# A change to a kernel

A Trainium2 kernel in raw Bass. Each change is traced through the code before it is run; then its result is given, and at the end why.

## The inputs

From the reference program:

~~~python
kernel_name = 'mk_gps_d1_gnn_r8_3b8bc5'
~~~

The reference program's inputs, by name, type and shape:

~~~text
x: float32 [1250, 512]
src: int32 [20000]
dst: int32 [20000]
edge_type_2: int32 [20000]
L0_gnn_basis1: float32 [30, 512, 512]
L0_gnn_att1: float32 [2, 30]
L0_gnn_gate_w1: float32 [2, 512, 1]
L0_gnn_root1: float32 [512, 512]
L0_gnn_bias1: float32 [512]
L0_gnn_basis2: float32 [30, 512, 512]
L0_gnn_att2: float32 [2, 30]
L0_gnn_gate_w2: float32 [2, 512, 1]
L0_gnn_root2: float32 [512, 512]
L0_gnn_bias2: float32 [512]
L0_mix_ln1_g: float32 [2, 512]
L0_mix_ln1_b: float32 [2, 512]
L0_mix_ln2_g: float32 [2, 512]
L0_mix_ln2_b: float32 [2, 512]
L0_mix_Wq: float32 [2, 512, 512]
L0_mix_bq: float32 [2, 512]
L0_mix_Wk: float32 [2, 512, 512]
L0_mix_bk: float32 [2, 512]
L0_mix_Wv: float32 [2, 512, 512]
L0_mix_bv: float32 [2, 512]
L0_mix_Wo: float32 [2, 512, 512]
L0_mix_bo: float32 [2, 512]
L0_mix_proj: float32 [2, 256, 64]
L0_mix_W1: float32 [2, 512, 2048]
L0_mix_b1: float32 [2, 2048]
L0_mix_W2: float32 [2, 2048, 512]
L0_mix_b2: float32 [2, 512]
L0_ffn_Wq: float32 [512, 1024]
L0_ffn_bq: float32 [1024]
L0_ffn_keys: float32 [8, 2, 256, 64]
L0_ffn_w_down: float32 [65536, 512]
L0_ffn_w_up: float32 [65536, 512]
~~~

## The kernel

This version passes the check below. Parts that the changes do not touch are left out, as marked.

~~~python
from contextlib import ExitStack
import concourse.bass as bass
from concourse import mybir
F32 = mybir.dt.float32
I32 = mybir.dt.int32
U32 = mybir.dt.uint32
ALU = mybir.AluOpType
ACT = mybir.ActivationFunctionType
AX = mybir.AxisListType.X
ds = bass.ds
NODES, DIM, EDGES = 1250, 512, 20000
P = 125
TILES = NODES // P
PAIRS = TILES // 2
PT = 2 * P
KC = DIM // 128
BASES, RELS = 30, 2
HEADS, HD, FEATS = 8, 64, 256
# ... lines 19 to 21 left out
GROUPS = EDGES // P
CELLS = RELS * NODES * NODES
COLT = RELS * TILES
NORM = HD ** -0.25
EPS_K = 1e-4
EPS_LN = 1e-5
PKH, NKEYS, TOPK, HALF = 8, 256, 8, 64
SLOTS = PKH * TOPK
RING = 16
ROUNDS = SLOTS // RING
DRING = 8
HOLD = 8
MAGIC = float(0x5F3759DF)
def build(nc, a, out):
    with ExitStack() as ctx:
        def sb(name, shape, dt=F32):
            return ctx.enter_context(nc.sbuf_tensor(name, shape, dt))
        def sem(name):
            return ctx.enter_context(nc.semaphore(name))
        def dram(name, shape, dt=F32):
            return nc.dram_tensor(name, shape, dt, kind="Internal").ap()
        adj = dram("adj", [CELLS + 128, 1])
# ... lines 44 to 50 stand in the diff
        h = sb("h", [P, TILES, DIM])
        ident = sb("ident", [128, 128])
        ones = sb("ones", [HEADS, P])
        zeros = sb("zeros", [128, 128])
        headsel = sb("headsel", [128, KC, HEADS])
        att_b = sb("att_b", [128, 2, RELS * BASES])
        wreg = sb("wreg", [128, 4, 4 * DIM])
        projbd = sb("projbd", [128, 2 * FEATS])
        biasb = sb("biasb", [P, 2, DIM])
        cols = sb("cols", [128, 64])
        big = sb("big", [128, 20480])
        qv = sb("qv", [128, 10200])
        stage = sb("stage", [128, 5120])
        ctx_flat = sb("ctx_flat", [128, 2 * HEADS * (HD + 1)])
        ctx_sb = ctx_flat[:, :].rearrange("p (u d) -> p u d", u=2 * HEADS)
        st6 = sb("st6", [P, TILES, 6])
        mv = sb("mv", [P, TILES, 2])
        rs = sb("rs", [P, 4, TILES])
        small = sb("small", [P, 408])
        psum = [ctx.enter_context(nc.psum_tensor(f"bank{i}", [128, 512], F32)) for i in range(8)]
        def view(region, at, shape, parts=128):
            n = 1
            for s in shape:
                n *= s
            v = region[0:parts, at:at + n]
            if len(shape) == 2:
                v = v.rearrange("p (a b) -> p a b", a=shape[0])
            if len(shape) == 3:
                v = v.rearrange("p (a b c) -> p a b c", a=shape[0], b=shape[1])
            return v
# ... lines 81 to 96 left out
        kdash = view(big, 0, [TILES, HEADS * FEATS], P)
# ... lines 98 to 108 left out
        w1_sb = view(big, 0, [KC, HID])
        w2_sb = view(big, 8192, [HC, DIM])
        act_t = view(big, 16384, [HH, PT])
        wrel = qv[:, 0:8192].rearrange("p (l r k) -> p l r k", l=2, r=2)
        zrel = view(big, 0, [COLT, DIM], P)
        xroot = view(big, 10240, [TILES, DIM], P)
        x1 = view(big, 15360, [TILES, DIM], P)
        wflat = wreg[:, :, :].rearrange("p a b -> p (a b)")
        slab = wflat[0:P, 0:5000].rearrange("p (s c r) -> p s c r", s=2, c=COLT)
        root_sb = wflat[:, 5120:7168].rearrange("p (k n) -> p k n", k=KC)
# ... lines 119 to 121 left out
        keybd = wflat[:, 4096:8192].rearrange("p (h n) -> p h n", h=PKH)
        wqf = wflat[:, 0:4096].rearrange("p (k n) -> p k n", k=KC)
        diags = view(stage, 2024, [DRING, P], P)
        res_p = view(stage, 3024, [2, DIM], P)
        ring = [region[0:P, at + DIM * n:at + DIM * n + DIM] for region, at, count in ((qv, 5592, 9), (ctx_flat, 0, 2), (stage, 4048, 2), (big, 18384, 3))
# ... lines 127 to 147 left out
        slots = qv[0:P, 5056:5120].bitcast(I32)
# ... lines 149 to 151 left out
        vals = view(qv, 5256, [SLOTS], P)
        idx_dn = qv[0:P, 5320:5336].bitcast(I32)
        idx_up = qv[0:P, 5336:5352].bitcast(I32)
        dots = view(qv, 5352, [RING], P)
        wts = view(qv, 5368, [RING], P)
        iota8 = view(qv, 5384, [TOPK], P)
        iota8_u = qv[0:P, 5392:5400].bitcast(I32)
        s_xin = sem("x_loaded")
        s_const = sem("constants_made")
        s_edge = sem("edges_loaded")
        s_cell = sem("cells_step")
        s_cellp = sem("cells_transposed")
        s_cellsb = sem("cells_t_copied")
        s_cellw = sem("cells_t_written")
        s_cellb = sem("cells_broadcast")
        s_code = sem("edge_code_made")
        s_idx = sem("edge_index_made")
        s_adjz = sem("adjacency_zeroed")
        s_stg = sem("group_index_staged")
        s_adj = sem("group_added")
        s_ln = sem("ln0_step")
# ... lines 173 to 188 stand in the diff
        g_cnt = sb("g_cnt", [P, 1])
        tick = sb("tick", [1, 12 + 2 + 4 * SLOTS // HOLD])
        holds = [0, 0]
        def hold_dve():
            holds[0] = (holds[0] + 1) % 12
            nc.vector.memset(tick[:, holds[0]:holds[0] + 1], 0.0)
        def hold_pool():
            holds[1] += 1
            return nc.gpsimd.tensor_tensor(tick[:, 11 + holds[1]:12 + holds[1]], ones[0:1, 0:1], ones[0:1, 0:1], ALU.add)
        def rsqrt(dve, s, n, src, c0, w, row=0):
            v, y, t = (rs[:, k, c0:c0 + w] for k in (1, row, 2))
            yi, vi = y.bitcast(I32), v.bitcast(I32)
            nc.vector.tensor_scalar(v, src, EPS_LN, None, ALU.add).then_inc(s, 1)
            dve.wait_ge(s, n + 1)
            nc.vector.tensor_scalar(yi, vi, -0.5, MAGIC, ALU.mult, ALU.add).then_inc(s, 1)
            n += 2
            for _ in range(4):
                dve.wait_ge(s, n)
                nc.vector.tensor_tensor(t, y, y, ALU.mult).then_inc(s, 1)
                dve.wait_ge(s, n + 1)
                nc.vector.tensor_tensor(t, t, v, ALU.mult).then_inc(s, 1)
                dve.wait_ge(s, n + 2)
                nc.vector.tensor_scalar(t, t, -0.5, 1.5, ALU.mult, ALU.add).then_inc(s, 1)
                dve.wait_ge(s, n + 3)
                nc.vector.tensor_tensor(y, y, t, ALU.mult).then_inc(s, 1)
                n += 4
            return n
        RSQ = 18
        LN0_DONE = 3 * TILES + RSQ
        def setup_pool():
            nc.gpsimd.memset(ident[:, :], 0.0).then_inc(s_const, 1)
            nc.gpsimd.memset(ones[:, :], 1.0).then_inc(s_const, 1)
            nc.gpsimd.memset(zeros[:, :], 0.0).then_inc(s_const, 1)
            nc.gpsimd.memset(headsel[:, :, :], 0.0).then_inc(s_const, 1)
            nc.gpsimd.memset(wmask, 257.0).then_inc(s_const, 1)
            nc.gpsimd.memset(zbuf, 0.0).then_inc(s_const, 1)
            nc.gpsimd.iota(trash.bitcast(I32), pattern=[[0, GROUPS]], base=CELLS, channel_multiplier=1).then_inc(s_const, 1)
            nc.gpsimd.wait_ge(s_const, 7)
            nc.gpsimd.affine_select(out=ident[:, :], in_=ident[:, :], compare_op=ALU.not_equal, fill=1.0, base=0,
                                    pattern=[[-1, 128]], channel_multiplier=1).then_inc(s_const, 1)
            nc.gpsimd.affine_select(out=wmask, in_=wmask, compare_op=ALU.is_gt, fill=1.0, base=0,
                                    pattern=[[-1, P]], channel_multiplier=1).then_inc(s_const, 1)
            nc.gpsimd.wait_ge(s_const, 9)
            for c in range(KC):
                for s in range(2):
                    nc.gpsimd.memset(headsel[64 * s:64 * s + 64, c, 2 * c + s:2 * c + s + 1], 1.0).then_inc(s_const, 1)
        CONSTS = 9 + 2 * KC
        def adjacency_pool(pool):
            pool.wait_ge(s_idx, 4)
            pool.wait_ge(s_adjz, 5 * 16)
            def add_group(g):
                nc.gpsimd.tensor_copy(g_idx[:, :], e_idx[:, ds(g, 1)]).then_inc(s_stg, 1)
                nc.gpsimd.tensor_copy(g_cnt[:, :], e_cnt[:, ds(g, 1)]).then_inc(s_stg, 1)
                pool.wait_ge(s_stg, g * 2 + 2)
                hold_pool()
                nc.gpsimd.indirect_dma_start(
                    out=adj, out_offset=bass.IndirectOffsetOnAxis(ap=g_idx[:, :], axis=0), in_=g_cnt[:, :],
                    in_offset=None, bounds_check=CELLS + 127, oob_is_err=True, compute_op=ALU.add).then_inc(s_adj, 16)
            add_group(0)
            with pool.Fori(1, GROUPS) as g:
                pool.wait_ge(s_adj, g * 16)
                add_group(g)
        def setup_sp(sp):
            sp.dma_start(h[:, :, :], tok(a["x"])).then_inc(s_xin, 16)
            for n, name in enumerate(("src", "dst", "edge_type_2")):
# ... lines 254 to 269 stand in the diff
            dve.wait_ge(s_cell, 1)
            nc.vector.tensor_scalar(e_f[:, 2, :], e_f[:, 2, :], 0.0, float(NODES), ALU.not_equal, ALU.mult).then_inc(s_cell, 1)
            dve.wait_ge(s_cell, 2)
            nc.vector.tensor_tensor(e_f[:, 2, :], e_f[:, 2, :], e_f[:, 1, :], ALU.add).then_inc(s_cell, 1)
            dve.wait_ge(s_cell, 3)
            nc.vector.scalar_tensor_tensor(cell, e_f[:, 2, :], float(NODES), e_f[:, 0, :], ALU.mult, ALU.add).then_inc(s_cell, 1)
            dve.wait_ge(s_cellp, 1)
            nc.vector.tensor_copy(cell_ts[:, 0, :], psum[0][:, 0:P]).then_inc(s_cellsb, 1)
            nc.vector.tensor_copy(cell_ts[0:GROUPS - 128, 1, :], psum[0][0:GROUPS - 128, 128:128 + P]).then_inc(s_cellsb, 1)
            dve.wait_ge(s_xin, 16)
            for t in range(TILES):
                nc.vector.bn_stats(st6[:, t, :], h[:, t, :]).then_inc(s_ln, 1)
            dve.wait_ge(s_ln, TILES)
            for t in range(TILES):
                nc.vector.bn_aggr(mv[:, t, :], st6[:, t, :]).then_inc(s_ln, 1)
            dve.wait_ge(s_ln, 2 * TILES)
            rsqrt(dve, s_ln, 2 * TILES, mv[:, :, 1], 0, TILES)
# ... lines 287 to 297 stand in the diff
            nc.vector.tensor_copy(trash, trash.bitcast(I32)).then_inc(s_cell, 1)
            dve.wait_ge(s_cell, 6)
            nc.vector.tensor_tensor(trash, trash, cell, ALU.subtract).then_inc(s_idx, 1)
            dve.wait_ge(s_idx, 2)
            nc.vector.tensor_tensor(trash, trash, flag, ALU.mult).then_inc(s_idx, 1)
            dve.wait_ge(s_idx, 3)
            nc.vector.tensor_tensor(e_idx[:, :], trash, cell, ALU.add).then_inc(s_idx, 1)
        def setup_pe(pe):
            pe.wait_ge(s_const, CONSTS)
            pe.wait_ge(s_cell, 4)
            nc.tensor.transpose(psum[0][:, 0:P], cell[:, 0:128], ident[0:P, 0:P])
            nc.tensor.transpose(psum[0][0:GROUPS - 128, 128:128 + P], cell[:, 128:GROUPS], ident[0:P, 0:P]).then_inc(s_cellp, 1)
        ADDS = dict(w=13 * 16, pj=32, pjT=1, pjS=4, stat=1 + 2 * TILES + RSQ, z=TILES, yT_pe=KC * PAIRS, yT=KC * PAIRS, q_pe=KC * PAIRS,
                    sq=2 * KC * PAIRS, k=KC * PAIRS, k_pe=KC * PAIRS, v_pe=TILES, v=TILES, dg_pe=PAIRS, dg=PAIRS,
                    kd_pe=4 * TILES, kmx=4 * TILES, kd=4 * TILES, gmx=5, gmx_pe=2, kneg=1, kx=TILES, kf=TILES, ctx_pe=TILES, ctx=4,
                    qs=PAIRS, qd_pe=4 * TILES, qm=4 * TILES, qn=4 * TILES, qx=4 * TILES, qT_pe=4 * TILES, qT=4 * TILES, o_pe=TILES,
                    rd=2 * TILES, o=2 * TILES, oT_pe=TILES, oT=TILES, at_pe=TILES, hat=2 * TILES, mw=48, ln2=(4 + RSQ) * PAIRS,
                    z2=TILES, y2_pe=KC * PAIRS, y2=KC * PAIRS, f1_pe=HC * PAIRS, f1=HC * PAIRS, f2_pe=TILES, hf=2 * TILES)
        m = {name: sem("mix_" + name) for name in ADDS}
        s_comb = sem("bases_added")
# ... lines 318 to 341 stand in the diff
            sp.wait_ge(m["ctx"], l * ADDS["ctx"] + 4)
            sp.dma_start(w1_sb, a["L0_mix_W1"][l].rearrange("(k p) n -> p k n", p=128)).then_inc(m["mw"], 16)
            sp.dma_start(w2_sb, a["L0_mix_W2"][l].rearrange("(k p) n -> p k n", p=128)).then_inc(m["mw"], 16)
            sp.dma_start(b_2, a["L0_mix_b2"][l].partition_broadcast(P)).then_inc(m["mw"], 16)
        def bases_sp(sp, l=0):
            sp.wait_ge(m["hat"], 2 + 2 * TILES)
            sp.sem_inc(s_comb, 2 * BRING)
            with sp.Fori(0, PAIRS) as i:
                for n in range(BLOCKS):
                    gl, b = n // (BLOCKS // 2), n % (BLOCKS // 2)
                    sp.wait_ge(s_comb, i * (2 * BLOCKS) + 2 * n + 2)
                    sp.dma_start(wreg[:, n % BRING, :].rearrange("p (k n) -> p k n", k=KC),
                                 a[f"L0_gnn_basis{gl + 1}"][ds(i * (BLOCKS // 2) + b, 1), :, :].rearrange("o (k p) n -> p (o k) n", p=128)
                                 ).then_inc(s_basis[n % BRING], 16)
        def attn1_dve(dve, l):
            dve.wait_ge(m["pjT"], l * ADDS["pjT"] + 1)
            for s in range(2):
                rows = slice(64 * s, 64 * s + 64)
                nc.vector.memset(projbd[rows, FEATS * (1 - s):FEATS * (2 - s)], 0.0).then_inc(m["pjS"], 1)
                nc.vector.tensor_scalar(projbd[rows, FEATS * s:FEATS * s + FEATS], psum[7][rows, 0:FEATS], NORM, None,
                                        ALU.mult).then_inc(m["pjS"], 1)
            if l == 1:
# ... lines 364 to 370 stand in the diff
            dve.wait_ge(m["stat"], l * ADDS["stat"] + 1 + TILES)
            for t in range(TILES):
                nc.vector.bn_aggr(mv[:, t, :], st6[:, t, :]).then_inc(m["stat"], 1)
            dve.wait_ge(m["stat"], l * ADDS["stat"] + 1 + 2 * TILES)
            n = rsqrt(dve, m["stat"], l * ADDS["stat"] + 1 + 2 * TILES, mv[:, :, 1], 0, TILES)
            dve.wait_ge(m["stat"], n)
            dve.wait_ge(m["w"], l * ADDS["w"] + W_LOADS)
            if l == 0:
                dve.sem_inc(m["yT_pe"], KC)
            with dve.Fori(0, PAIRS) as i:
                dve.wait_ge(m["yT_pe"], l * ADDS["yT_pe"] + i * KC + KC)
                for j in range(2):
                    nc.vector.tensor_scalar(zst[:, j, :], sq1(h[:, ds(i * 2 + j, 1), :]), mv[:, ds(i * 2 + j, 1), 0:1].rearrange("p a b -> p (a b)"),
                                            rs[:, 0, ds(i * 2 + j, 1)], ALU.subtract, ALU.mult).then_inc(m["z"], 1)
                for c in range(KC):
                    dve.wait_ge(m["k_pe"], l * ADDS["k_pe"] + i * KC + c + 1)
                    nc.vector.tensor_scalar(k_t[:, c, :], psum[4 + c % 2][:, 0:PT], c_bk[:, c:c + 1], None, ALU.add).then_inc(m["k"], 1)
                for j in range(2):
                    dve.wait_ge(m["v_pe"], l * ADDS["v_pe"] + i * 2 + j + 1)
# ... lines 390 to 395 stand in the diff
                for n in range(8):
                    j, c = n // 4, n % 4
# ... lines 398 to 403 stand in the diff
            nc.vector.tensor_reduce(kmax_t, psum[0][0:HEADS, 0:P], AX, ALU.max).then_inc(m["gmx"], 1)
            dve.wait_ge(m["gmx"], l * ADDS["gmx"] + 2)
            nc.vector.tensor_scalar(kmax_d, ident[0:HEADS, 0:HEADS], kmax_t, None, ALU.mult).then_inc(m["gmx"], 1)
            dve.wait_ge(m["gmx_pe"], l * ADDS["gmx_pe"] + 2)
            nc.vector.tensor_copy(kmax_all, psum[1][0:P, 0:HEADS]).then_inc(m["gmx"], 1)
            dve.wait_ge(m["gmx"], l * ADDS["gmx"] + 4)
            dve.wait_ge(m["dg"], l * ADDS["dg"] + PAIRS)
            nc.vector.tensor_tensor(kneg, diag[:, :, 1, :], kmax_all.unsqueeze(1).to_broadcast([P, TILES, HEADS]), ALU.add).then_inc(m["gmx"], 1)
            dve.wait_ge(m["gmx"], l * ADDS["gmx"] + 5)
            nc.vector.tensor_scalar(kneg, kneg, -1.0, None, ALU.mult).then_inc(m["kneg"], 1)
        def attn1_pe(pe, l):
            pe.wait_ge(m["pj"], l * ADDS["pj"] + 32)
            if l == 0:
                pe.wait_ge(s_const, CONSTS)
            else:
                pe.wait_ge(g_sem[1]["out"], OUT_DONE)
            for k in range(2):
                mm = nc.tensor.transpose(psum[7][:, 128 * k:128 * k + 128], proj_st[:, k, :], ident[:, :])
            mm.then_inc(m["pjT"], 1)
            pe.wait_ge(m["w"], l * ADDS["w"] + W_LOADS)
            pe.wait_ge(m["pjS"], l * ADDS["pjS"] + 4)
            if l == 0:
                pe.sem_inc(m["dg"], 1)
            if l == 0:
                pe.sem_inc(m["sq"], 4)
            if l == 0:
                pe.sem_inc(m["k"], 2)
            if l == 0:
                pe.sem_inc(m["kd"], 2)
            with pe.Fori(0, PAIRS) as i:
                pe.wait_ge(m["z"], l * ADDS["z"] + i * 2 + 2)
                pe.wait_ge(m["dg"], l * ADDS["dg"] + i + 1)
                for c in range(KC):
                    for j in range(2):
# ... lines 438 to 441 left out
                for c in range(KC):
                    pe.wait_ge(m["sq"], l * ADDS["sq"] + i * KC * 2 + 2 * c + 1)
                    for k in range(KC):
                        mm = nc.tensor.matmul(psum[2 + c % 2][:, 0:PT], wreg[:, 0, 512 * k + 128 * c:512 * k + 128 * c + 128],
# ... lines 446 to 448 left out
                    for k in range(KC):
                        mm = nc.tensor.matmul(psum[4 + c % 2][:, 0:PT], wreg[:, 1, 512 * k + 128 * c:512 * k + 128 * c + 128],
                                              y_t[:, k, :], start=(k == 0), stop=(k == KC - 1))
                    mm.then_inc(m["k_pe"], 1)
                for j in range(2):
                    pe.wait_ge(m["kd"], l * ADDS["kd"] + i * 8 + j + 1)
                    for k in range(KC):
                        mm = nc.tensor.matmul(psum[6 + j][0:P, :], y_t[:, k, P * j:P * j + P], wreg[:, 2, 512 * k:512 * k + 512],
                                              start=(k == 0), stop=(k == KC - 1))
                    mm.then_inc(m["v_pe"], 1)
                pe.wait_ge(m["sq"], l * ADDS["sq"] + i * KC * 2 + 2 * KC + 4)
                for j in range(2):
                    for s in range(2):
                        for c in range(KC):
                            mm = nc.tensor.matmul(psum[0][0:P, 16 * j + 8 * s:16 * j + 8 * s + 8], sq[:, s, c, P * j:P * j + P],
                                                  headsel[:, c, :], start=(c == 0), stop=(c == KC - 1), skip_group_check=True)
                mm.then_inc(m["dg_pe"], 1)
                pe.wait_ge(m["v"], l * ADDS["v"] + i * 2 + 2)
                for n in range(8):
                    j, c = n // 4, n % 4
                    if n >= 2:
                        pe.wait_ge(m["kd"], l * ADDS["kd"] + i * 8 + n + 1)
                    nc.tensor.matmul(psum[6 + n % 2][0:P, :], k_t[:, c, P * j:P * j + P], projbd[:, :], start=True, stop=True).then_inc(m["kd_pe"], 1)
            pe.wait_ge(m["gmx"], l * ADDS["gmx"] + 1)
            pe.wait_ge(m["dg"], l * ADDS["dg"] + 1 + PAIRS)
            nc.tensor.transpose(psum[0][0:HEADS, 0:P], kmax_all, ident[0:P, 0:P]).then_inc(m["gmx_pe"], 1)
            pe.wait_ge(m["gmx"], l * ADDS["gmx"] + 3)
# ... lines 476 to 484 stand in the diff
                    nc.scalar.activation(y_t[:, c, :], psum[c // 2][:, 256 * (c % 2):256 * (c % 2) + PT], ACT.Identity,
                                         bias=c_b1[:, c:c + 1], scale=c_g1[:, c:c + 1]).then_inc(m["yT"], 1)
                for c in range(KC):
                    act.wait_ge(m["q_pe"], l * ADDS["q_pe"] + i * KC + c + 1)
                    nc.scalar.activation(q_t[:, c, ds(i * PT, PT)], psum[2 + c % 2][:, 0:PT], ACT.Identity,
                                         bias=c_bq[:, c:c + 1])
                    nc.scalar.activation(sq[:, 0, c, :], psum[2 + c % 2][:, 0:PT], ACT.Square, bias=c_bq[:, c:c + 1]).then_inc(m["sq"], 1)
                    act.wait_ge(m["k"], l * ADDS["k"] + i * KC + c + 3)
                    nc.scalar.activation(sq[:, 1, c, :], k_t[:, c, :], ACT.Square).then_inc(m["sq"], 1)
                for n in range(8):
                    j, c = n // 4, n % 4
                    act.wait_ge(m["kmx"], l * ADDS["kmx"] + i * 8 + n + 1)
                    nc.scalar.activation(sq1(kdash[:, ds(i * 2 + j, 1), 512 * c:512 * c + 512]), psum[6 + n % 2][0:P, :],
                                         ACT.Copy).then_inc(m["kd"], 1)
        def attn2_act(act, l):
            act.wait_ge(m["kneg"], l * ADDS["kneg"] + 1)
            act.wait_ge(m["kd"], l * ADDS["kd"] + 2 + 4 * TILES)
            if l == 0:
                act.sem_inc(m["ctx_pe"], 2)
            with act.Fori(0, PAIRS) as i:
                for j in range(2):
                    act.wait_ge(m["ctx_pe"], l * ADDS["ctx_pe"] + i * 2 + j + 1)
                    for hh in range(HEADS):
                        op = nc.scalar.activation(kfeat[:, j, FEATS * hh:FEATS * hh + FEATS],
                                                  sq1(kdash[:, ds(i * 2 + j, 1), FEATS * hh:FEATS * hh + FEATS]), ACT.Exp,
                                                  bias=sq1(kneg[:, ds(i * 2 + j, 1), hh:hh + 1]))
                    op.then_inc(m["kx"], 1)
        def attn2_dve(dve, l):
            with dve.Fori(0, PAIRS) as i:
# ... lines 514 to 519 left out
        def attn2_pe(pe, l):
            pe.wait_ge(m["gmx"], l * ADDS["gmx"] + 4)
            pe.wait_ge(m["sq"], l * ADDS["sq"] + 4 + 2 * KC * PAIRS)
            for b in range(4):
                nc.tensor.matmul(psum[b][:, 0:4 * (HD + 1)], zeros[:, :], wreg[:, 0, 0:4 * (HD + 1)], start=True, stop=False, skip_group_check=True)
            with pe.Fori(0, PAIRS) as i:
                for j in range(2):
                    pe.wait_ge(m["kf"], l * ADDS["kf"] + i * 2 + j + 1)
                    for u in range(2 * HEADS):
                        mm = nc.tensor.matmul(psum[u // 4][:, (HD + 1) * (u % 4):(HD + 1) * (u % 4 + 1)], kfeat[:, j, 128 * u:128 * u + 128],
                                              v_aug[:, ds(i * 2 + j, 1), u // 2, :].rearrange("p o d -> p (o d)"),
# ... lines 531 to 533 left out
        def attn3_dve(dve, l):
            dve.wait_ge(m["ctx_pe"], l * ADDS["ctx_pe"] + 2 + TILES)
            with dve.Fori(0, PAIRS) as i:
                nc.vector.tensor_copy(q_st, q_t[:, :, ds(i * PT, PT)]).then_inc(m["qs"], 1)
                def normalize(j):
                    dve.wait_ge(m["o_pe"], l * ADDS["o_pe"] + i * 2 + j + 1)
                    for b in range(2):
                        nc.vector.reciprocal(rden[:, j, 4 * b:4 * b + 4].unsqueeze(2),
                                             psum[4 + b][0:P, 0:4 * (HD + 1)].rearrange("p (h d) -> p h d", h=4)[:, :, HD:HD + 1]).then_inc(m["rd"], 1)
                    dve.wait_ge(m["rd"], l * ADDS["rd"] + i * 4 + 2 * j + 2)
                    for b in range(2):
                        nc.vector.tensor_tensor(o_sb[:, j, 256 * b:256 * b + 256].rearrange("p (h d) -> p h d", h=4),
                                                psum[4 + b][0:P, 0:4 * (HD + 1)].rearrange("p (h d) -> p h d", h=4)[:, :, 0:HD],
                                                rden[:, j, 4 * b:4 * b + 4].unsqueeze(2).to_broadcast([P, 4, HD]), ALU.mult).then_inc(m["o"], 1)
                def residual(j):
                    ht = sq1(h[:, ds(i * 2 + j, 1), :])
# ... lines 550 to 553 left out
                for n in range(STEPS + 1):
                    if n < STEPS:
# ... lines 556 to 559 left out
                        nc.vector.scalar_tensor_tensor(qneg[:, n % 2, :], qmax[:, n % 2, :], -1.0,
                                                       diag[:, ds(i * 2 + j, 1), 0, 2 * c:2 * c + 2].rearrange("p o s -> p (o s)"),
                                                       ALU.mult, ALU.subtract).then_inc(m["qn"], 1)
                    if n >= 1:
                        dve.wait_ge(m["qT_pe"], l * ADDS["qT_pe"] + i * STEPS + n + 2)
                        nc.vector.tensor_scalar(qfeat_t[:, (n - 1) % 2, :], psum[2 + (n - 1) % 2][:, 0:4 * P], EPS_K, None, ALU.add).then_inc(m["qT"], 1)
                    if n == 6:
                        normalize(0)
                residual(0)
                normalize(1)
                residual(1)
        def attn3_act(act, l):
            if l == 0:
                act.sem_inc(m["qT_pe"], 2)
            with act.Fori(0, PAIRS) as i:
                def turn(j):
                    act.wait_ge(m["oT_pe"], l * ADDS["oT_pe"] + i * 2 + j + 1)
                    nc.scalar.activation(o_t[:, j, :], psum[6][:, 0:4 * P], ACT.Copy).then_inc(m["oT"], 1)
                for n in range(STEPS):
                    act.wait_ge(m["qn"], l * ADDS["qn"] + i * STEPS + n + 1)
                    act.wait_ge(m["qT_pe"], l * ADDS["qT_pe"] + i * STEPS + n + 1)
                    for s in range(2):
                        op = nc.scalar.activation(qfeat[:, n % 2, FEATS * s:FEATS * s + FEATS], psum[n % 2][0:P, FEATS * s:FEATS * s + FEATS],
                                                  ACT.Exp, bias=qneg[:, n % 2, s:s + 1])
                    op.then_inc(m["qx"], 1)
                turn(0)
# ... lines 586 to 591 stand in the diff
                pe.sem_inc(m["qT"], 2)
            if l == 0:
                pe.sem_inc(m["o"], 2)
            if l == 0:
                pe.sem_inc(m["oT"], 1)
            if l == 0:
                pe.sem_inc(m["hat"], 2)
            with pe.Fori(0, PAIRS) as i:
                pe.wait_ge(m["qs"], l * ADDS["qs"] + i + 1)
                def out_proj(j):
                    pe.wait_ge(m["o"], l * ADDS["o"] + i * 4 + 2 * j + 4)
                    pe.wait_ge(m["oT"], l * ADDS["oT"] + i * 2 + j + 1)
                    for k in range(KC):
                        mm = nc.tensor.transpose(psum[6][:, P * k:P * k + P], o_sb[:, j, 128 * k:128 * k + 128], ident[0:P, 0:P])
                    mm.then_inc(m["oT_pe"], 1)
                def out_mm(j):
                    pe.wait_ge(m["oT"], l * ADDS["oT"] + i * 2 + j + 2)
                    pe.wait_ge(m["hat"], l * ADDS["hat"] + i * 4 + 2 * j + 1)
                    for k in range(KC):
                        mm = nc.tensor.matmul(psum[7][0:P, :], o_t[:, j, P * k:P * k + P], wreg[:, 3, 512 * k:512 * k + 512],
                                              start=(k == 0), stop=(k == KC - 1))
                    mm.then_inc(m["at_pe"], 1)
# ... lines 614 to 643 left out
        def ffn_z(dve, l, i, mean, rstd):
            dve.wait_ge(m["y2_pe"], l * ADDS["y2_pe"] + i * KC + KC)
            for j in range(2):
                nc.vector.tensor_scalar(zst[:, j, :], sq1(h[:, ds(i * 2 + j, 1), :]), mean[j], rstd[j],
                                        ALU.subtract, ALU.mult).then_inc(m["z2"], 1)
        def ffn_take(dve, l, i):
            for j in range(2):
                ht = sq1(h[:, ds(i * 2 + j, 1), :])
                dve.wait_ge(m["f2_pe"], l * ADDS["f2_pe"] + i * 2 + j + 1)
                nc.vector.tensor_tensor(ht, psum[5 + j][0:P, :], ht, ALU.add).then_inc(m["hf"], 1)
                dve.wait_ge(m["hf"], l * ADDS["hf"] + i * 4 + 2 * j + 3)
                nc.vector.tensor_tensor(ht, ht, b_2, ALU.add).then_inc(m["hf"], 1)
        def mlp_dve(dve):
# ... lines 657 to 663 left out
            with dve.Fori(0, PAIRS) as i:
                for j in range(2):
                    nc.vector.bn_stats(st6[:, j, :], sq1(h[:, ds(i * 2 + j, 1), :])).then_inc(m["ln2"], 1)
# ... lines 667 to 674 left out
                for n in range(BLOCKS):
# ... lines 676 to 678 left out
                    for r in range(RELS):
                        nc.vector.scalar_tensor_tensor(wrel[:, gl, r, :], wreg[:, n % BRING, :], att_b[:, gl, ds(i * (BLOCKS // 2) + (r * BASES + b), 1)],
                                                       wrel[:, gl, r, :], ALU.mult, ALU.add).then_inc(s_comb, 1)
                ffn_take(dve, 0, i)
            dve.wait_ge(m["hf"], 2 + 2 * TILES)
        def ffn_pe(pe, l, i):
# ... lines 685 to 691 left out
            pe.wait_ge(m["hf"], l * ADDS["hf"] + i * 4 + 2)
# ... lines 693 to 710 left out
        def mlp_pe(pe):
            mlp_start_pe(pe, 0)
            pe.sem_inc(m["f1"], 4)
            pe.sem_inc(m["hf"], 2)
            with pe.Fori(0, PAIRS) as i:
# ... lines 716 to 724 left out
        def mlp_act(act):
            with act.Fori(0, PAIRS) as i:
                ffn_act(act, 0, i)
        g_names = "w x xT_pe xT gt_pe gt z_pe z r agg out xin st".split()
        g_sem = [{n: sem(f"gcn{gl}_{n}") for n in g_names} for gl in range(2)]
        s_slab = [[sem(f"gcn{gl}_slab_{j}") for j in range(2)] for gl in range(2)]
        OUT_DONE = 4 + 2 * TILES
# ... lines 732 to 734 left out
        def gcn_sp(sp, gl):
            g = g_sem[gl]
            if gl == 0:
                sp.wait_ge(s_comb, COMB_DONE)
                sp.wait_ge(s_adj, 16 * GROUPS)
                sp.wait_ge(m["hf"], 2 + 2 * TILES)
                sp.wait_ge(s_xnw, 16)
            else:
                sp.wait_ge(g_sem[0]["r"], 2 + TILES)
                sp.wait_ge(g_sem[0]["agg"], 2 + TILES)
# ... lines 745 to 747 left out
            sp.dma_start(b_g, a[f"L0_gnn_bias{gl + 1}"].partition_broadcast(P)).then_inc(g["w"], 16)
            if gl == 0:
                with sp.Fori(0, PAIRS) as i:
                    sp.wait_ge(g["xT_pe"], i * 2 + 2)
                    sp.dma_start(gx, tok(xn_d)[:, ds(i * 2, 2), :]).then_inc(g["x"], 16)
            sp.sem_inc(g["agg"], 2)
            with sp.Fori(0, PAIRS) as i:
                for j in range(2):
                    sp.wait_ge(g["agg"], i * 2 + j + 1)
                    sp.dma_start(slab[:, j, :, :], adj_2d[:, ds(i * PT + j * P, P)].rearrange("(c p) r -> p c r", p=P)).then_inc(s_slab[gl][j], 16)
                if gl == 1:
                    sp.wait_ge(g["out"], i * 4 + 8)
                    sp.dma_start(tok(res_d)[:, ds(i * 2, 2), :], gx).then_inc(g["st"], 16)
        def gcn_x_act(act, gl):
            g = g_sem[gl]
            with act.Fori(0, PAIRS) as i:
                act.wait_ge(g["out"], i * 4 + 4)
                act.dma_start(xin, tok(a["x"])[:, ds(i * 2, 2), :]).then_inc(g["xin"], 16)
        def gcn_pe(pe, gl):
            g = g_sem[gl]
            pe.wait_ge(g["w"], 64)
            pe.wait_ge(m["hf"], 2 + 2 * TILES)
            pe.sem_inc(g["z"], 4)
            pe.sem_inc(g["r"], 2)
            with pe.Fori(0, PAIRS) as i:
# ... lines 773 to 796 left out
            with pe.Fori(0, PAIRS) as i:
# ... lines 798 to 803 left out
        def gcn_act(act, gl):
            g = g_sem[gl]
            act.sem_inc(g["gt"], 2)
            act.sem_inc(g["xT_pe"], 2)
            with act.Fori(0, PAIRS) as i:
# ... lines 809 to 811 left out
                for j in range(2):
# ... lines 813 to 815 left out
                    for r in range(RELS):
                        act.wait_ge(g["z_pe"], i * 6 + 3 * j + r + 1)
                        nc.scalar.activation(sq1(zrel[:, ds(i * 2 + (j + r * TILES), 1), :]), psum[2 + 3 * j + r][0:P, :], ACT.Identity,
                                             scale=gate[:, j, r:r + 1]).then_inc(g["z"], 1)
        def gcn_dve(dve, gl):
            g = g_sem[gl]
            dve.wait_ge(g["w"], 64)
            dve.sem_inc(g["st"], 16)
            if gl == 1:
                dve.wait_ge(g_sem[0]["out"], OUT_DONE)
            with dve.Fori(0, PAIRS) as i:
                if gl == 1:
                    dve.wait_ge(g["xT_pe"], i * 2 + 2)
                    nc.vector.tensor_copy(gx, x1[:, ds(i * 2, 2), :]).then_inc(g["x"], 1)
                for j in range(2):
                    dve.wait_ge(g["z_pe"], i * 6 + 3 * j + 3)
                    nc.vector.tensor_tensor(sq1(xroot[:, ds(i * 2 + j, 1), :]), psum[4 + 3 * j][0:P, :], b_g, ALU.add).then_inc(g["r"], 1)
            with dve.Fori(0, PAIRS) as i:
                if gl == 1:
                    dve.wait_ge(g["st"], i * 16 + 16)
                for j in range(2):
                    dve.wait_ge(g["agg"], i * 2 + j + 3)
                    t = i * 2 + j
                    dst = sq1(x1[:, ds(t, 1), :]) if gl == 0 else gx[:, j, :]
                    nc.vector.tensor_tensor(dst, psum[j][0:P, :], sq1(xroot[:, ds(t, 1), :]), ALU.add).then_inc(g["out"], 1)
# ... lines 841 to 853 left out
        slots_of = [slots, biasb[:, 1, 0:SLOTS].bitcast(I32)]
# ... lines 855 to 861 left out
        def mem_sp(sp):
# ... lines 863 to 870 left out
            sp.wait_ge(g_sem[1]["st"], 16 + 16 * PAIRS)
            sp.dma_start(res_p, tok(res_d)[:, 0:2, :]).then_inc(p_res, 16)
            def store(i, j):
                sp.wait_ge(p_out, i * 2 + (j + 2))
                sp.dma_start(tok(out)[:, ds(i * 2 + j, 1), :], acc_of[j].unsqueeze(1)).then_inc(s_out[j], 16)
            with sp.Fori(0, PAIRS - 1) as i:
                sp.wait_ge(p_h, i * 2 + 2)
                sp.dma_start(res_p, tok(res_d)[:, ds(i * 2 + 2, 2), :]).then_inc(p_res, 16)
# ... lines 879 to 884 left out
        def mem_pool(pool):
# ... lines 886 to 908 left out
            with pool.Fori(0, PAIRS) as i:
                tile(i, 0)
                tile(i, 1)
        def mem_pe(pe):
# ... lines 913 to 962 left out
            with pe.Fori(0, PAIRS - 1) as i:
# ... lines 964 to 968 left out
        def mem_act(act):
# ... lines 970 to 1007 left out
            with act.Fori(0, PAIRS - 1) as i:
# ... lines 1009 to 1013 left out
        def top_steps(dve, t, par, emit=True):
# ... lines 1015 to 1031 left out
            step(nc.vector.tensor_tensor(sums.rearrange("p h (i j) -> p h i j", i=TOPK), top_v[:, :, 0, :].unsqueeze(3).to_broadcast([P, PKH, TOPK, TOPK]),
                                         top_v[:, :, 1, :].unsqueeze(2).to_broadcast([P, PKH, TOPK, TOPK]), ALU.add))
# ... lines 1034 to 1042 left out
            for s, (where, got) in enumerate(((hi_f, pick_a), (lo_f, pick_b))):
                step(nc.vector.tensor_tensor(pick.rearrange("p h k j -> p (h k) j"), where.unsqueeze(2).to_broadcast([P, SLOTS, TOPK]),
                                             iota8.unsqueeze(1).to_broadcast([P, SLOTS, TOPK]), ALU.is_equal))
                step(nc.vector.tensor_tensor(pick, pick, top_f[:, :, s, :].unsqueeze(2).to_broadcast([P, PKH, TOPK, TOPK]), ALU.mult))
                step(nc.vector.tensor_reduce(got, pick.rearrange("p h k j -> p (h k) j"), AX, ALU.add))
            step(nc.vector.scalar_tensor_tensor(slot_f, pick_a, float(NKEYS), pick_b, ALU.mult, ALU.add))
            nc.vector.tensor_copy(slots_of[par], slot_f).then_inc(p_slots, 1)
            nc.vector.tensor_tensor(probs, best_v, best_v[:, :, 0:1].to_broadcast([P, PKH, TOPK]), ALU.subtract).then_inc(p_exp, 1)
# ... lines 1051 to 1053 left out
            step(nc.vector.tensor_tensor(probs, probs, prob_s.unsqueeze(2).to_broadcast([P, PKH, TOPK]), ALU.mult))
        TOPN = 4 * PKH + 2 + 2 * PKH + 4 + 6 + 1 + 3
        def mem_dve(dve):
# ... lines 1057 to 1066 left out
            def norm2(i):
                ffn_z(dve, 1, i, [mv[:, ds(i * 2 + j, 1), 0:1].rearrange("p a b -> p (a b)") for j in range(2)],
                      [rs[:, 3, ds(i * 2 + j, 1)] for j in range(2)])
            def finish(i):
                ffn_take(dve, 1, i)
                dve.wait_ge(p_res, i * 16 + 16)
                dve.wait_ge(m["hf"], ADDS["hf"] + i * 4 + 6)
                for j in range(2):
                    ht = sq1(h[:, ds(i * 2 + j, 1), :])
# ... lines 1076 to 1078 left out
                for j in range(2):
                    nc.vector.bn_stats(st6[:, j, :], sq1(h[:, ds(i * 2 + j, 1), :])).then_inc(p_ln, 1)
# ... lines 1081 to 1087 left out
            def prepare(t, j):
                nc.vector.tensor_scalar(xl, sq1(h[:, ds(t, 1), :]), mvm[:, j, 0:1], rs[:, 0, j:j + 1], ALU.subtract, ALU.mult).then_inc(p_x, 1)
                top_steps(dve, t, j)
            def dots(i, j, first=0, n=SLOTS):
                for s in range(first, first + n):
                    dve.wait_ge(s_row[s % RING], landed(i * 2, j, s))
                    nc.vector.tensor_tensor_reduce(out=ring[s % RING], in0=ring[s % RING], in1=xl, scale=1.0, scalar=0.0,
                                                   op0=ALU.mult, op1=ALU.add, accum_out=inner[:, s:s + 1]).then_inc(p_dn, 1)
            def weigh(i, j):
                dve.wait_ge(p_dn, i * (2 * SLOTS) + ((j + 1) * SLOTS))
                dve.wait_ge(p_diag, i * (2 * SLOTS) + (j * SLOTS + 1))
                nc.vector.scalar_tensor_tensor(vals, inner, 0.0, probs.rearrange("p h k -> p (h k)"), ALU.max, ALU.mult).then_inc(p_vals, 1)
            def take(i, j):
                dve.wait_ge(s_out[j], i * 16 + 16)
                dve.wait_ge(p_up, i * (2 * SLOTS) + (RING + (j + 1) * SLOTS))
                nc.vector.tensor_tensor(acc_of[j], psum[7][0:P, :], sq1(h[:, ds(i * 2 + j, 1), :]), ALU.add).then_inc(p_out, 1)
# ... lines 1104 to 1108 left out
            norm2(0)
            finish(0)
            prepare(0, 0)
            with dve.Fori(0, PAIRS - 1) as i:
                norm2(i + 1)
                dots(i, 0)
                weigh(i, 0)
                prepare(i * 2 + 1, 1)
                take(i, 0)
                dots(i, 1, 0, TAKE_AT)
                finish(i + 1)
                dots(i, 1, TAKE_AT, SLOTS - TAKE_AT)
                weigh(i, 1)
                prepare(i * 2 + 2, 0)
                take(i, 1)
            dots(PAIRS - 1, 0)
            weigh(PAIRS - 1, 0)
            prepare(TILES - 1, 1)
            take(PAIRS - 1, 0)
            dots(PAIRS - 1, 1)
            weigh(PAIRS - 1, 1)
            take(PAIRS - 1, 1)
# ... lines 1131 to 1142 stand in the diff
        def _(pool):
            setup_pool()
            adjacency_pool(pool)
            mem_pool(pool)
        @block.tensor
        def _(pe):
            setup_pe(pe)
            for l in range(2):
                attn1_pe(pe, l)
                attn2_pe(pe, l)
                attn3_pe(pe, l)
                if l == 0:
                    mlp_pe(pe)
                    gcn_pe(pe, 0)
                    gcn_pe(pe, 1)
            mem_pe(pe)
        @block.scalar
        def _(act):
            for l in range(2):
                attn1_act(act, l)
                attn2_act(act, l)
# ... lines 1164 to 1196 left out
~~~

## The check

Each version is built for the chip and then run in the instruction-level simulator with its race detector on. The run must end, and the outputs must be finite and agree with the reference within bounds. A version can fail by a data race, a semaphore race, a deadlock, NaN or inf, wrong values, a read of memory that it has not written, or a refusal by the build. The simulator fills memory that was never written with NaN and refuses most reads of bytes that still belong to an earlier tile.

## Change 1, to the kernel above

~~~diff
--- before.py
+++ after.py
@@ -44,7 +44,7 @@
         cells_t = dram("cells_t", [GROUPS, P])
         xn_d = dram("xn_d", [NODES, DIM])
         res_d = dram("res_d", [NODES, DIM])
-        adj_zero = adj[0:CELLS, :].rearrange("(z p w) o -> z p (w o)", z=5, p=P)
+        adj_zero = adj[0:CELLS, :].rearrange("(z p f w) o -> z p f (w o)", z=5, p=P, f=4)
         adj_2d = adj[0:CELLS, :].rearrange("(k r) o -> k (r o)", r=NODES)
         def tok(ap):
             return ap.rearrange("(t p) d -> p t d", p=P)
@@ -173,16 +173,14 @@
         s_xnw = sem("xn_written")
         s_att = sem("att_loaded")
         block = ctx.enter_context(nc.Block())
-        cellb = view(big, 0, [GROUPS, P], P)
-        e_raw = qv[0:P, 0:480].bitcast(I32).rearrange("p (s g) -> p s g", s=3)
-        e_f = view(qv, 480, [3, GROUPS], P)
-        cell = view(qv, 960, [GROUPS], P)
-        code = view(qv, 1120, [GROUPS], P)
-        flag = view(qv, 1280, [GROUPS], P)
-        trash = view(qv, 1440, [GROUPS], P)
-        wmask = view(qv, 1600, [P], P)
-        cell_ts = view(qv, 1856, [2, P])
-        zbuf = view(qv, 2200, [5000], P)
+        cellb = big[0:P, :].rearrange("p (c w) -> p c w", c=PAIRS)
+        CHUNK = GROUPS // PAIRS
+        e_raw = qv[0:P, 5000:5480].bitcast(I32).rearrange("p (s g) -> p s g", s=3)
+        e_f = view(qv, 5480, [3, GROUPS], P)
+        cell_ts = view(qv, 5960, [2, P])
+        cell, code, flag, trash = (view(ctx_flat, 256 + GROUPS * n, [GROUPS], P) for n in range(4))
+        wmask = view(ctx_flat, 256 + 4 * GROUPS, [P], P)
+        zbuf = wflat[0:P, 6144:6144 + CELLS // (20 * P)]
         e_idx = sb("e_idx", [P, GROUPS], I32)
         e_cnt = sb("e_cnt", [P, GROUPS])
         g_idx = sb("g_idx", [P, 1], I32)
@@ -254,16 +252,19 @@
                 sp.dma_start(e_raw[:, n, :], a[name].rearrange("(p g) -> p g", p=P)).then_inc(s_edge, 16)
             sp.dma_start(att_b[:, 0, :], a["L0_gnn_att1"].rearrange("r b -> (r b)").partition_broadcast(128)).then_inc(s_att, 16)
             sp.dma_start(att_b[:, 1, :], a["L0_gnn_att2"].rearrange("r b -> (r b)").partition_broadcast(128)).then_inc(s_att, 16)
-            sp.wait_ge(s_const, 7)
-            for n in range(5):
-                sp.dma_start(adj_zero[n], zbuf).then_inc(s_adjz, 16)
+            attn_loads_sp(sp, 0)
             sp.wait_ge(s_cellsb, 2)
             sp.dma_start(cells_t[0:128, :], cell_ts[:, 0, :]).then_inc(s_cellw, 16)
             sp.dma_start(cells_t[128:GROUPS, :], cell_ts[0:GROUPS - 128, 1, :]).then_inc(s_cellw, 16)
             sp.wait_ge(s_cellw, 32)
-            sp.dma_start(cellb, cells_t.rearrange("g p -> (g p)").partition_broadcast(P).rearrange("q (g p) -> q g p", g=GROUPS)).then_inc(s_cellb, 16)
+            sp.dma_start(cellb[:, :, 0:CHUNK * P], cells_t.rearrange("g p -> (g p)").partition_broadcast(P).rearrange("q (c w) -> q c w", c=PAIRS)).then_inc(s_cellb, 16)
             sp.wait_ge(s_ln, LN0_DONE)
             sp.dma_start(tok(xn_d), h[:, :, :]).then_inc(s_xnw, 16)
+            sp.wait_ge(s_const, 7)
+            for n in range(5):
+                sp.dma_start(adj_zero[n], zbuf.unsqueeze(1).to_broadcast([P, 4, CELLS // (20 * P)])).then_inc(s_adjz, 16)
+            sp.wait_ge(s_adjz, 5 * 16)
+            wo_load_sp(sp, 0)
         def setup_dve(dve):
             dve.wait_ge(s_edge, 48)
             nc.vector.tensor_copy(e_f, e_raw).then_inc(s_cell, 1)
@@ -287,11 +288,13 @@
             dve.wait_ge(s_ln, 2 * TILES + RSQ)
             for t in range(TILES):
                 nc.vector.tensor_scalar(h[:, t, :], h[:, t, :], mv[:, t, 0:1], rs[:, 0, t:t + 1], ALU.subtract, ALU.mult).then_inc(s_ln, 1)
-            dve.wait_ge(s_const, CONSTS)
+        def merge_dve(dve, i):
             dve.wait_ge(s_cellb, 16)
-            with dve.Fori(0, GROUPS) as g:
-                nc.vector.scalar_tensor_tensor(cellb[:, ds(g, 1), :].rearrange("p a b -> p (a b)"), cellb[:, ds(g, 1), :].rearrange("p a b -> p (a b)"), cell[:, ds(g, 1)], wmask,
-                                               ALU.is_equal, ALU.mult, accum_out=code[:, ds(g, 1)]).then_inc(s_code, 1)
+            for n in range(CHUNK):
+                part = big[0:P, ds(i * 4096 + P * n, P)]
+                nc.vector.scalar_tensor_tensor(part, part, cell[:, ds(i * CHUNK + n, 1)], wmask,
+                                               ALU.is_equal, ALU.mult, accum_out=code[:, ds(i * CHUNK + n, 1)]).then_inc(s_code, 1)
+        def edge_index_dve(dve):
             dve.wait_ge(s_code, GROUPS)
             nc.vector.tensor_copy(e_cnt[:, :], code).then_inc(s_idx, 1)
             nc.vector.tensor_scalar(flag, code, 256.0, None, ALU.is_ge).then_inc(s_cell, 1)
@@ -318,24 +321,22 @@
         s_comb0 = sem("relation_sums_zeroed")
         s_basis = [sem(f"basis_ring_{n}") for n in range(4)]
         proj_st = ctx_flat[:, 0:256].rearrange("p (k d) -> p k d", k=2)
-        W_LOADS = 13 * 16
+        W_LOADS = 12 * 16
         BLOCKS = 2 * BASES // PAIRS
         BRING = 4
         def sq1(ap):
             return ap.rearrange("p a b -> p (a b)")
-        def mix_loads_sp(sp, l):
-            if l == 1:
-                sp.wait_ge(g_sem[1]["out"], OUT_DONE)
-                sp.wait_ge(m["hf"], 2 + 2 * TILES)
-            for n, name in enumerate(("Wq", "Wk", "Wv", "Wo")):
+        def wo_load_sp(sp, l):
+            sp.wait_ge(m["w"], l * ADDS["w"] + W_LOADS)
+            sp.dma_start(wreg[:, 3, :].rearrange("p (k n) -> p k n", k=KC), a["L0_mix_Wo"][l].rearrange("(k p) n -> p k n", p=128)).then_inc(m["w"], 16)
+        def attn_loads_sp(sp, l):
+            for n, name in enumerate(("Wq", "Wk", "Wv")):
                 sp.dma_start(wreg[:, n, :].rearrange("p (k n) -> p k n", k=KC),
                              a["L0_mix_" + name][l].rearrange("(k p) n -> p k n", p=128)).then_inc(m["w"], 16)
             for c, name in ((c_g1, "ln1_g"), (c_b1, "ln1_b"), (c_g2, "ln2_g"), (c_b2, "ln2_b"), (c_bq, "bq"), (c_bk, "bk"), (c_h1, "b1")):
                 sp.dma_start(c, a["L0_mix_" + name][l].rearrange("(k p) -> p k", p=128), allow_slow_non_contiguous=True).then_inc(m["w"], 16)
             for b, name in ((b_v, "bv"), (b_o, "bo")):
                 sp.dma_start(b, a["L0_mix_" + name][l].partition_broadcast(P)).then_inc(m["w"], 16)
-            if l == 1:
-                sp.wait_ge(m["pjT"], 1)
             for s in range(2):
                 sp.dma_start(proj_st[:, :, 64 * s:64 * s + 64], a["L0_mix_proj"][l].rearrange("(k p) d -> p k d", p=128)).then_inc(m["pj"], 16)
         def mlp_loads_sp(sp, l):
@@ -364,7 +365,8 @@
                 dve.wait_ge(g_sem[1]["z"], 4 + 2 * TILES)
                 dve.wait_ge(g_sem[1]["st"], 16 + 16 * PAIRS)
             else:
-                dve.wait_ge(s_adjz, 5 * 16)
+                dve.wait_ge(s_cellw, 32)
+                dve.wait_ge(s_const, CONSTS)
             nc.vector.memset(v_aug[:, :, :, HD:HD + 1].rearrange("p t h o -> p (t h) o"), 1.0).then_inc(m["stat"], 1)
             for t in range(TILES):
                 nc.vector.bn_stats(st6[:, t, :], h[:, t, :]).then_inc(m["stat"], 1)
@@ -390,6 +392,8 @@
                     nc.vector.tensor_tensor(v_aug[:, ds(i * 2 + j, 1), :, 0:HD].rearrange("p o h d -> p (o h) d"),
                                             psum[6 + j][0:P, :].rearrange("p (h d) -> p h d", h=HEADS),
                                             b_v.rearrange("p (h d) -> p h d", h=HEADS), ALU.add).then_inc(m["v"], 1)
+                if l == 0:
+                    merge_dve(dve, i)
                 dve.wait_ge(m["dg_pe"], l * ADDS["dg_pe"] + i + 1)
                 nc.vector.tensor_scalar(diag[:, ds(i * 2, 2), :, :].rearrange("p t s h -> p (t s h)"), psum[0][0:P, 0:32],
                                         0.5 * NORM * NORM, None, ALU.mult).then_inc(m["dg"], 1)
@@ -398,6 +402,8 @@
                     dve.wait_ge(m["kd_pe"], l * ADDS["kd_pe"] + i * 8 + n + 1)
                     nc.vector.tensor_reduce(sq1(kmax[:, ds(i * 2 + j, 1), 2 * c:2 * c + 2]),
                                             psum[6 + n % 2][0:P, :].rearrange("p (s m) -> p s m", s=2), AX, ALU.max).then_inc(m["kmx"], 1)
+            if l == 0:
+                edge_index_dve(dve)
             dve.wait_ge(m["kmx"], l * ADDS["kmx"] + 4 * TILES)
             nc.vector.tensor_reduce(kmax_all, kmax.rearrange("p t h -> p h t"), AX, ALU.max).then_inc(m["gmx"], 1)
             dve.wait_ge(m["gmx_pe"], l * ADDS["gmx_pe"] + 1)
@@ -476,9 +482,6 @@
             nc.tensor.matmul(psum[1][0:P, 0:HEADS], ones[:, :], kmax_d, start=True, stop=True).then_inc(m["gmx_pe"], 1)
         def attn1_act(act, l):
             act.wait_ge(m["w"], l * ADDS["w"] + W_LOADS)
-            if l == 0:
-                act.wait_ge(s_idx, 4)
-                act.wait_ge(s_adjz, 5 * 16)
             with act.Fori(0, PAIRS) as i:
                 for c in range(KC):
                     act.wait_ge(m["yT_pe"], l * ADDS["yT_pe"] + i * KC + 2 * (c // 2) + 2 + KC)
@@ -586,6 +589,7 @@
                 turn(1)
         def attn3_pe(pe, l):
             pe.wait_ge(m["ctx"], l * ADDS["ctx"] + 4)
+            pe.wait_ge(m["w"], l * ADDS["w"] + W_LOADS + 16)
             if l == 0:
                 pe.sem_inc(m["qx"], 2)
             if l == 0:
@@ -1131,12 +1135,13 @@
         @block.sync
         def _(sp):
             setup_sp(sp)
-            mix_loads_sp(sp, 0)
             mlp_loads_sp(sp, 0)
             bases_sp(sp)
             gcn_sp(sp, 0)
             gcn_sp(sp, 1)
-            mix_loads_sp(sp, 1)
+            sp.wait_ge(g_sem[1]["out"], OUT_DONE)
+            attn_loads_sp(sp, 1)
+            wo_load_sp(sp, 1)
             mlp_loads_sp(sp, 1)
             mem_sp(sp)
         @block.gpsimd
~~~

### Trace

1. The diff, in order:
 - `adj_zero` gains a factor f=4.
 - Setup buffers move: `cellb` over `big` in five rows of 4096; `e_raw`, `e_f`, `cell_ts` to qv 5000 and up; `cell`, `code`, `flag`, `trash`, `wmask` to ctx_flat; `zbuf` to wflat 6144.
 - `setup_sp` loads the attention weights early, zeroes adj after `xn_d`, then loads Wo.
 - `setup_dve` loses the merge loop and its waits; `merge_dve` and `edge_index_dve` are new.
 - `W_LOADS` becomes 12*16; Wo gets its own function; the l=1 waits on hf and pjT go.
 - `attn1_dve`: for l=0, `s_cellw` and `s_const` replace `s_adjz`; merge and index calls go in.
 - `attn1_act` loses its s_idx and s_adjz waits; `attn3_pe` gains a wait on `m["w"]`.
 - The SP sequence is reworded.

2. Shapes. CELLS = 2*1250*1250 = 3125000 = 5*125*4*1250, and CELLS // 2500 = 1250, so source and destination are both [125, 4, 1250]. A source may repeat in a DMA, as the Trainium skill's DMA page states. zbuf covers 6144..7393, inside the Wo slot 6144..8191. ctx_flat has 1040 columns: the four arrays take 256..895, wmask 896..1020, proj_st 0..255. No overlap.

3. Does the Wo load overwrite zbuf too early? SP executes `sp.wait_ge(s_adjz, 5 * 16)` before `wo_load_sp`. The zeroing waits `s_const` at 7, the count of the seven first Pool writes, with the zbuf memset among them. Closed.

4. Count of `m["w"]`: 3 matrices, 7 columns and 2 biases give 12*16 = 192; Wo brings 208 = ADDS["w"]. For l=1 the waits are 400 and 416. Wo is issued only after 192 (or 400), so no partial count of it can meet the earlier wait. The one PE reader of `wreg[:, 3, ...]` in print, `out_mm`, sits behind the new 208 wait.

5. Merge indices. CHUNK = 160/5 = 32 and 32*125 = 4000, below 4096. Trip 0, n=0 reads big 0..124 against cell column 0. Trip 2, n=1 reads 8317..8441 against column 65, which the broadcast DMA puts at row 2, offset 125. Trip 4, n=31 starts at 16384+3875 = 20259 and ends at 20383. `s_code` reaches 160, which `edge_index_dve` awaits. `wmask` and `trash` are Pool-made; DVE waits `s_const` at CONSTS before either.

6. Does ACT write kdash over cells not yet merged? kdash pair i is big i*4096..i*4096+4095, exactly merge trip i's row. ACT writes it after `m["kmx"]` at i*8+n+1, and those reduces follow merge i in the DVE queue, which the skill calls strict FIFO. The DMA has filled all of big by the `s_cellb` wait in trip 0. Closed for every trip.

7. v_aug and q_t are defined in left-out lines. The waits indicate that v_aug shares the new qv area: DVE awaits `s_cellw` at 32, so both DMA reads of cell_ts are over, and e_raw and e_f are read by earlier DVE operations. The exact overlap cannot be checked.

8. Deadlock? SP waits in turn on cellsb (DVE and PE setup), cellw, s_ln, const, adjz and w; none depends on a later SP instruction. In the l=1 loads, OUT_DONE of gcn 1 comes from DVE, which itself made the hf increments earlier, and PE made pjT long before. The dropped waits are implied.

9. Which waits left with the merge loop? The old order on DVE was: normalize h, wait s_const and s_cellb, merge with `s_code`, `dve.wait_ge(s_code, GROUPS)`, then the s_cell and s_idx waits. All came before `attn1_dve`. The s_code increments sit behind the h writes on the same queue, so that wait proved the h writes complete. Is anything left that does so?

10. The new DVE order, l=0:
 - `nc.vector.tensor_scalar(h[:, t, :], h[:, t, :], ...).then_inc(s_ln, 1)` for t = 0..9, bringing s_ln to 48 = LN0_DONE;
 - `dve.wait_ge(m["pjT"], ... + 1)`;
 - four projbd writes;
 - `dve.wait_ge(s_cellw, 32)` and `dve.wait_ge(s_const, CONSTS)`;
 - the v_aug memset;
 - `nc.vector.bn_stats(st6[:, t, :], h[:, t, :])`.

 The last wait on s_ln in DVE is `2 * TILES + RSQ` = 38, met before any of the ten normalized tiles is written.

11. Could one of the three waits carry the order indirectly? pjT comes from a PE transpose behind `m["pj"]` and `s_const`, and PE setup needs s_cell at 4: all earlier than LN0. s_cellw comes from DMAs issued after `s_cellsb` at 2, whose DVE copies precede bn_stats of setup. s_const is Pool's. None follows s_ln 39..48. Only SP awaits LN0_DONE, for `xn_d`, and DVE does not await `s_xnw` here.

12. Does queue order suffice for this read? The skill's VectorE page says that the pipeline drain does not make a same-engine read-after-write safe and that a semaphore is needed in general; it also reports that one intervening DVE operation removed the stale read on silicon, and five stand here. The detector judges ordering rather than luck. The kernel waits on its own increments at such places, as with `dve.wait_ge(g_sem[0]["out"], OUT_DONE)` before copying x1. So the h tiles written in setup and read by bn_stats form an unordered pair, on every schedule.

13. Weighing. Counts, shapes, zbuf reuse and the kdash handover hold. The removed merge loop took with it the only ordering between LN0's writes of h and attention's bn_stats, and no printed line replaces it. The forecast is a reported race on h, on the Vector engine itself; the remaining doubt is whether the detector accepts the intervening operations as order.

Verdict before the run: it fails with a data race (chance of passing: 17 in 100).

### Result

The version failed with a data race.

~~~text
RaceCondition: Single-core race (core 0)
READ(h) without proper synchronization with prior op WRITE(h) which is DVE instruction #45, but this READ is only synchronized with DVE instructions through #44.
Prior Instruction I-6764 : DVE TensorScalarPtr wait:S[ln0_step]>=38 out=[dt.float32@h_set:[[5120, 125], [1, 512]]] in=[dt.float32@h_set:[[5120, 125], [1, 512]], dt.float32@mv_set:[[20, 125], [1, 1]], dt.float32@rs_set:[[40, 125], [1, 1]]] op0=AluOpType.subtract reverse0=False op1=AluOpType.mult reverse1=False apply_transpose=False is_tensor_scalar_addr=False is_scalar_tensor_tensor=False is_tensor_tensor_scan=False negate_second_output=False  update:S[ln0_step]++1
Current Instruction I-6782 : DVE BNStats out=[dt.float32@st6_set:[[60, 125], [1, 6]]] in=[dt.float32@h_set:[[5120, 125], [1, 512]]]  update:S[mix_stat]++1
~~~

## Trying a fix

Steps 9 to 11 name the fault. DVE instruction #45 is the first normalizing write of `h`, the BNStats is the attention's first, and "through #44" is `ln0_step` at 38. The repair supplies a wait for 48, `LN0_DONE`, beside the two waits that replaced the one on `s_adjz`.

~~~diff
--- before.py
+++ after.py
@@ -366,4 +366,5 @@
                 dve.wait_ge(g_sem[1]["st"], 16 + 16 * PAIRS)
             else:
+                dve.wait_ge(s_ln, LN0_DONE)
                 dve.wait_ge(s_cellw, 32)
                 dve.wait_ge(s_const, CONSTS)
~~~

The new wait is met only when all ten normalized tiles are written, so every `bn_stats` of the attention, and the later reads of `h` for `zst`, are ordered. All 48 increments stand before it on the same queue, so it cannot deadlock. Merge rows, `m["w"]` counts and the `zbuf` handover hold on a recount. What remains is an overlap in a left-out view, or an order that the first race hid. Chance of passing: 85 in 100.

The patched version passed the check.

The run confirms that the wait for `LN0_DONE` closes the reported race and that no other fault shows in the simulator; the patched version was not run on a chip. It cures the fault. DVE now waits for all ten normalized tiles before the `v_aug` memset; the four `projbd` writes stay ahead of the wait. The end of `setup_dve` would also have served.

## Why change 1 failed

The deciding rule comes from the message and from the VectorE page of the Trainium skill: a read on the Vector engine after a write on it needs a wait or an explicit drain between the two, the wait being for an increment that comes with the write or is ordered after it.

In the passing kernel the merge loop stood in `setup_dve`, and `dve.wait_ge(s_code, GROUPS)` counted increments queued behind the writes of `h`, so it ordered them too.

A second chain did the same. SP waited for `LN0_DONE` in `setup_sp` before `mix_loads_sp` loaded `proj_st`; the PE transpose waited for that load in `m["pj"]`, and DVE waited for the transpose in `m["pjT"]`. The change issues `attn_loads_sp(sp, 0)` before SP's wait for `LN0_DONE`, so this chain went as well.

Harm on a chip is not settled and not run: the skill page reports that one intervening DVE operation removed the stale read in its measured cases, and at least five stand here.

The trace in hindsight. Steps 9 to 11 decided it, and they hold. Step 13 is wrong to call the ordering in the merge loop the only one: the early weight loads removed the second chain, through `m["pjT"]`. Step 6 is inexact where it says that the DMA fills all of `big`: it fills 4000 of the 4096 columns in each row, which are all that the merge reads. Step 7 rested on the left-out `v_aug` lines. The patched version keeps the moved buffers, the early weight loads, the `zbuf` placement and the merge inside the loop, so its pass supports steps 2 to 8 in the simulator. Step 13's doubt, whether the detector takes intervening operations as order, is settled: it does not.

To carry over. When work is moved later, or a load is issued earlier, check which earlier writes the affected semaphore waits also ordered, directly or through another engine, and whether the next reader, on the same engine too, is still ordered after those writes.
